# A change to a kernel

A Trainium2 kernel in raw Bass. Each change is traced through the code before it is run; then its result is given, and at the end why.

## The inputs

From the reference program:

~~~python
kernel_name = 'mk_cond_resid_d4_seqx_r4_4a759b'
~~~

The reference program's inputs, by name, type and shape:

~~~text
x: float32 [8, 256, 1024]
condB_thresholds: float32 [8]
condB_deltas: float32 [8]
condB_zeropoints: float32 [8]
itok_B_3_7: int32 [8]
itok_B_0_2: int32 [8]
L1_cond_weight: float32 [8, 1024, 1024]
L2_cond_W: float32 [1024, 1024]
L2_cond_lora_A: float32 [5, 1024, 32]
L2_cond_lora_B_w: float32 [1024, 32]
L3_cond_A: float32 [8, 1024, 16]
L3_cond_B: float32 [8, 16, 1024]
~~~

## The kernel

This version passes the check below.

~~~python
import concourse.bass as bass
from concourse import mybir
from contextlib import ExitStack
def quantised_residual_adapter_stack(nc, x, params, w1, w2t, w2n, b3t, b2n, b2r, a3, la, ids_b, ids_a,
                                     own_rows, low_scale, ident, out, e_dram, g_dram):
    f32, f32r, bf16, i16 = mybir.dt.float32, mybir.dt.float32r, mybir.dt.bfloat16, mybir.dt.int16
    ALU = mybir.AluOpType
    ACT = mybir.ActivationFunctionType
    P = 128
    B, _, KT, T = x.shape
    OT = KT
    G = params.shape[2]
    NA = w1.shape[0]
    NL = la.shape[0]
    R2 = b2n.shape[2]
    R3 = a3.shape[0] // NA
    R = R2 + R3
    D = KT * P
    HALF = KT // 2
    CH = HALF * T
    TOP_LEVEL = 63.0
    MAGIC = 1.5 * 2.0 ** 23
    PAIRS = OT // 2
    OUT_BANKS = 2
    STEPS = 2 * G
    MASKS = STEPS - 2
    DUP = 64
    EH = NA * R2 // P
    LAST = B - 1
    TQ, MK = 4, 2
    ctx = ExitStack()
    with ctx:
        def sb(name, shape, dt=f32):
            return ctx.enter_context(nc.sbuf_tensor(name, shape, dt))
        def pb(name):
            return ctx.enter_context(nc.psum_tensor(name, [P, 512], f32))
        def sem(name):
            return ctx.enter_context(nc.semaphore(name))
        def chunk(t, c):
            return t[:, c * HALF:(c + 1) * HALF, :].rearrange("p k t -> p (k t)")
        xin = sb("xin", [P, KT, T])
        x1 = sb("x1", [P, KT, T])
        x2 = sb("x2", [P, 2, 2 * T])
        x2h = sb("x2h", [P, KT, T], f32r)
        x2l = sb("x2l", [P, KT, T], f32r)
        outb = sb("outb", [P, PAIRS, 2 * T])
        w1b = sb("w1b", [P, OT, KT * P])
        w2h = sb("w2h", [P, OT, KT * P], f32r)
        w2l = sb("w2l", [P, OT, KT * P], f32r)
        stage = sb("stage", [P, 2, KT * P])
        absx = sb("absx", [P, CH])
        tq = sb("tq", [P, TQ, CH])
        uq = sb("uq", [P, 2, CH])
        mask = sb("mask", [P, MK, CH], bf16)
        y = sb("y", [P, CH])
        par = sb("par", [P, 3, G])
        top = sb("top", [P, 8])
        negtop = sb("negtop", [P, 8])
        rdelta = sb("rdelta", [P, G])
        ylow = sb("ylow", [P, G])
        yhigh = sb("yhigh", [P, G])
        magic = sb("magic", [P, 1])
        top_spare = sb("top_spare", [P, 2])
        lscale = sb("lscale", [P, 1])
        ua = sb("ua", [P, D])
        uhh = sb("uhh", [P, D], f32r)
        ul0 = sb("ul0", [P, D], f32r)
        va = sb("va", [P, KT, R2])
        vg = sb("vg", [P, KT, R3])
        vh = sb("vh", [P, KT, P], f32r)
        vl = sb("vl", [P, KT, P], f32r)
        lowh = sb("lowh", [P, T], f32r)
        lows = sb("lows", [P, T], f32r)
        ycut = uq[:, 1, :]
        b3s = chunk(x1, 1).rearrange("p (k r) -> p k r", k=KT)
        a3s = outb[:, 0:2, :].rearrange("p j t -> p (j t)")
        b2s = outb[:, 2, 0:KT * R2].rearrange("p (k r) -> p k r", k=KT)
        rows = outb[:, 2, KT * R2:KT * R2 + NA]
        eye = outb[:, 3, 0:P]
        gsb = ua[:, :].rearrange("p (a k r) -> p a k r", a=NA, k=KT)
        b2rep = stage[:, 1, :]
        w2g = w1b
        dmask = va[:, :, :].rearrange("p k r -> p (k r)").rearrange("p (a r) -> p a r", a=NA)
        e_place = [x2[:, 0, :], x2[:, 1, :], outb[:, 0, :], outb[:, 1, :]]
        x2_bank = [pb(f"x2_bank{i}") for i in range(PAIRS)]
        out_bank = [pb(f"out_bank{i}") for i in range(OUT_BANKS)]
        low_bank = pb("low_bank")
        de_bank = pb("de_bank")
        e_bank = [x2_bank[PAIRS - 2], x2_bank[PAIRS - 1], low_bank, de_bank]
        par_in = sem("par_in")
        x_in = [sem(f"x_in{c}") for c in range(2)]
        w1_in = [sem(f"w1_in{j}") for j in range(OT // 2)]
        ua_zero = sem("ua_zero")
        b_in = sem("b_in")
        small_in = sem("small_in")
        w2g_in = [sem(f"w2g_in{j}") for j in range(KT // 2)]
        stage_in = [sem(f"stage_in{c}") for c in range(2)]
        u_in = sem("u_in")
        v_in = sem("v_in")
        store_done = [sem(f"store_done{c}") for c in range(2)]
        pads = sem("pads")
        par_step = sem("par_step")
        negtop_ready = sem("negtop_ready")
        abs_ready = sem("abs_ready")
        t_ready = sem("t_ready")
        mask_ready = sem("mask_ready")
        u_ready = sem("u_ready")
        clamped = sem("clamped")
        y_ready = sem("y_ready")
        y_cut = sem("y_cut")
        x1_ready = sem("x1_ready")
        pair_done = sem("pair_done")
        x2_ready = sem("x2_ready")
        out_ready = sem("out_ready")
        e_out = sem("e_out")
        diag_ready = sem("diag_ready")
        x2h_ready = sem("x2h_ready")
        x2l_ready = sem("x2l_ready")
        vh_ready = sem("vh_ready")
        vl_ready = sem("vl_ready")
        uh_ready = sem("uh_ready")
        ul_ready = sem("ul_ready")
        low_done = sem("low_done")
        lowh_ready = sem("lowh_ready")
        lows_ready = sem("lows_ready")
        d_done = sem("d_done")
        dmask_ready = sem("dmask_ready")
        g_tiles = sem("g_tiles")
        g_ready = sem("g_ready")
        e_done = sem("e_done")
        e_ready = sem("e_ready")
        w2h_ready = sem("w2h_ready")
        w2l_ready = sem("w2l_ready")
        block = ctx.enter_context(nc.Block())
        def group_of(s):
            return G - 1 - s % G
        def selections(b, s):
            return MASKS * b + s - s // G
        def x2_pairs(n):
            return PAIRS + n
        def out_pairs(n):
            return OUT_BANKS + n
        @block.sync
        def _(sp):
            def load_x(b, c):
                cut = slice(c * HALF, (c + 1) * HALF)
                sp.dma_start(xin[:, cut, :], x[bass.ds(b, 1), :, cut, :].rearrange("b p k t -> (b p) k t")) \
                    .then_inc(x_in[c], 16)
            def load_w1(a, j):
                sp.dma_start(w1b[:, 2 * j:2 * j + 2, :],
                             w1[bass.ds(a, 1), :, 2 * j:2 * j + 2, :].rearrange("a p j n -> (a p) j n")) \
                    .then_inc(w1_in[j], 16)
            def load_u(a):
                for r in (0, DUP):
                    sp.dma_start(ua[r:r + R2, :], e_dram[bass.ds(a, 1)].rearrange("a r n -> (a r) n")) \
                        .then_inc(u_in, 16)
                    sp.dma_start(ua[r + R2:r + R, :], a3[bass.ds(a * R3, R3), :]).then_inc(u_in, 16)
            def load_v(a, lab):
                sp.dma_start(va[:, :, :], la[bass.ds(lab, 1)].rearrange("a p k r -> (a p) k r")) \
                    .then_inc(v_in, 16)
                sp.dma_start(vg[:, :, :], g_dram[bass.ds(a, 1)].rearrange("a p k r -> (a p) k r")) \
                    .then_inc(v_in, 16)
            def ids_of(b):
                a = sp.value_load(ids_a[0:1, bass.ds(b, 1)], min_val=0, max_val=NA - 1)
                lab = sp.value_load(ids_b[0:1, bass.ds(b, 1)], min_val=0, max_val=NL - 1)
                return a, lab
            def store(b, c):
                sp.dma_start(out[bass.ds(b, 1), :, 2 * c:2 * c + 2, :].rearrange("b p j t -> (b p) j t"),
                             outb[:, 2 * c:2 * c + 2, :]).then_inc(store_done[c], 16)
            def load_w2g(i):
                sp.dma_start(w2g[:, i:i + 2, :], w2n[i:i + 2].rearrange("i p n -> p i n")).then_inc(w2g_in[i // 2], 16)
            sp.dma_start(par[:, :, :], params[:, :, :]).then_inc(par_in, 16)
            load_x(0, 0)
            for dst, src in ((b3s, b3t), (b2s, b2n), (eye, ident), (rows, own_rows)):
                sp.dma_start(dst, src).then_inc(b_in, 16)
            load_x(0, 1)
            load_w2g(0)
            for dst, src in ((lscale[:, :], low_scale), (a3s, a3), (b2rep, b2r)):
                sp.dma_start(dst, src).then_inc(small_in, 16)
            for i in range(2, KT, 2):
                load_w2g(i)
            a0, lab0 = ids_of(0)
            def store_e(e, done):
                h, n = divmod(e, 2)
                sp.wait_ge(e_ready, e + 1)
                sp.dma_start(e_dram.rearrange("(h a) r n -> h (a r) n", h=EH)[h, :, n * 512:(n + 1) * 512],
                             e_place[e]).then_inc(done, 16)
            def load_w2(i):
                sp.dma_start(stage[:, i % 2, :], w2t[i, :, :]).then_inc(stage_in[i % 2], 16)
            load_w2(0)
            for j in range(PAIRS):
                sp.wait_ge(g_tiles, 2 * (j + 1))
                load_w1(a0, j)
            sp.wait_ge(g_ready, 2)
            sp.dma_start(g_dram.rearrange("a p k r -> p a k r"), gsb[:, :, :, :]).then_inc(store_done[0], 16)
            sp.wait_ge(x1_ready, 1)
            load_x(1, 0)
            sp.wait_ge(e_done, 2 * EH)
            load_w2(1)
            for e in range(2 * EH - 1):
                store_e(e, e_out)
            store_e(2 * EH - 1, store_done[1])
            for i in range(2, OT):
                if i == OT // 2:
                    sp.wait_ge(x1_ready, 2)
                    load_x(1, 1)
                sp.wait_ge(w2l_ready, i - 1)
                load_w2(i)
                if i == 2:
                    sp.wait_ge(store_done[0], 16)
                    sp.wait_ge(store_done[1], 16)
                    sp.wait_ge(e_out, 16 * (2 * EH - 1))
                    load_v(a0, lab0)
                    sp.wait_ge(ua_zero, 1)
                    load_u(a0)
            def next_batch(b, ahead):
                a, lab = ids_of(b + 1)
                for j in range(PAIRS):
                    sp.wait_ge(pair_done, 2 * PAIRS * b + j + 1)
                    load_w1(a, j)
                if ahead:
                    sp.wait_ge(x1_ready, 2 * (b + 1) + 1)
                    load_x(b + 2, 0)
                sp.wait_ge(vl_ready, 4 * (b + 1))
                sp.wait_ge(ul_ready, b + 1)
                load_v(a, lab)
                load_u(a)
                for c in range(2):
                    sp.wait_ge(out_ready, out_pairs(PAIRS * b + 2 * c + 2))
                    store(b, c)
                if ahead:
                    sp.wait_ge(x1_ready, 2 * (b + 1) + 2)
                    load_x(b + 2, 1)
            with sp.Fori(0, LAST - 1) as b:
                next_batch(b, True)
            next_batch(LAST - 1, False)
            for j in range(PAIRS):
                sp.wait_ge(out_ready, out_pairs(PAIRS * LAST + j + 1))
                sp.dma_start(out[LAST, :, j, :], outb[:, j, :]).then_inc(store_done[j // 2], 16)
            for c in range(2):
                sp.wait_ge(store_done[c], 16 * (B + 2))
        @block.gpsimd
        def _(pool):
            nc.gpsimd.memset(vh[:, :, :].bitcast(f32), 0.0).then_inc(pads, 1)
            nc.gpsimd.memset(vl[:, :, :].bitcast(f32), 0.0).then_inc(pads, 1)
            nc.gpsimd.memset(ul0[:, :].bitcast(f32), 0.0).then_inc(pads, 1)
            pool.wait_ge(b_in, 64)
            for o in range(OT):
                pool.wait_ge(stage_in[o % 2], 16 * (o // 2 + 1))
                diag = stage[:, o % 2, o * P:(o + 1) * P]
                nc.gpsimd.tensor_tensor(diag, diag, eye, ALU.add).then_inc(diag_ready, 1)
                pool.wait_ge(diag_ready, o + 1)
                nc.gpsimd.tensor_scalar(w2h[:, o, :], stage[:, o % 2, :], 1.0, None, ALU.mult) \
                    .then_inc(w2h_ready, 1)
                pool.wait_ge(w2h_ready, o + 1)
                nc.gpsimd.tensor_tensor(w2l[:, o, :], stage[:, o % 2, :], w2h[:, o, :].bitcast(f32),
                                        ALU.subtract).then_inc(w2l_ready, 1)
                if o == 0:
                    pool.wait_ge(store_done[0], 16)
                    nc.gpsimd.memset(ua[:, :], 0.0).then_inc(ua_zero, 1)
        D_AT, G_AT, E_AT = 9, (10, 12), (12, 13, 14, 14)
        FIRST, SECOND, LATER = range(3)
        ACT_V, DVE_V = 2, 3
        ACT_U, DVE_U = 4, (8, 5, 5)
        ACT_X2, DVE_X2 = ((5, 6, 7, 8), (6, 7, 8, 9), (8, 9, 10, 10)), ((4, 5, 6, 7), (5, 6, 7, 8), (7, 8, 9, 9))
        ACT_LOW, DVE_LOW = (9, 10, 12), (9, 9, 12)
        ACT_OUT = ((10, 12, STEPS + 3, STEPS + 5), (12, 13, STEPS + 3, STEPS + 5), (14, 15, STEPS + 3, STEPS + 5))
        @block.scalar
        def _(act):
            def multiple(b, s, first=False):
                c, g = s // G, group_of(s)
                if s % G == 0:
                    act.wait_ge(x_in[c], 16 * (b + 1))
                if not (first and s < TQ):
                    act.wait_ge(clamped, STEPS * b + s - TQ + 1)
                nc.scalar.activation(tq[:, s % TQ, :], chunk(xin, c), ACT.Identity, bias=magic[:, 0:1],
                                     scale=rdelta[:, g:g + 1]).then_inc(t_ready, 1)
            def exceeds(b, s, first=False):
                c, g = s // G, group_of(s)
                if s % G == 1:
                    if not (first and c == 0):
                        act.wait_ge(y_cut, 2 * b + c)
                    nc.scalar.activation(absx[:, :], chunk(xin, c), ACT.Abs).then_inc(abs_ready, 1)
                    act.wait_ge(abs_ready, 2 * b + c + 1)
                if s % G:
                    if first and s == 1:
                        act.wait_ge(negtop_ready, 1)
                    if not (first and s <= MK):
                        act.wait_ge(y_ready, selections(b, s - MK))
                    nc.scalar.activation(mask[:, s % MK, :], absx[:, :], ACT.Relu,
                                         bias=negtop[:, g:g + 1], scale=1.0).then_inc(mask_ready, 1)
            def quantiser(b, s, first=False):
                multiple(b, s, first)
                if s >= 2:
                    exceeds(b, s - 2, first)
                elif not first:
                    exceeds(b - 1, s - 2 + STEPS)
            def round_x2(b, j):
                act.wait_ge(x2_ready, x2_pairs(PAIRS * b + j + 1))
                nc.scalar.activation(x2h[:, 2 * j:2 * j + 2, :].rearrange("p k t -> p (k t)"),
                                     x2[:, j % 2, :], ACT.Copy).then_inc(x2h_ready, 1)
            def round_v(b, first):
                act.wait_ge(v_in, 32 * (b + 1))
                if not first:
                    act.wait_ge(low_done, b)
                for c in (0, DUP):
                    nc.scalar.activation(vh[:, :, c:c + R2], va[:, :, :], ACT.Copy).then_inc(vh_ready, 1)
                    nc.scalar.activation(vh[:, :, c + R2:c + R], vg[:, :, :], ACT.Copy).then_inc(vh_ready, 1)
            def round_u(b, first):
                act.wait_ge(u_in, 64 * (b + 1))
                if not first:
                    act.wait_ge(pair_done, 2 * PAIRS * b)
                nc.scalar.activation(uhh[:, :], ua[:, :], ACT.Copy).then_inc(uh_ready, 1)
            def round_low(b):
                act.wait_ge(low_done, b + 1)
                nc.scalar.activation(lowh[:, :], low_bank[:, 0:T], ACT.Copy, scale=lscale[:, 0:1]) \
                    .then_inc(lowh_ready, 1)
                nc.scalar.activation(lows[0:DUP, :], low_bank[0:DUP, 0:T], ACT.Copy,
                                     scale=lscale[0:DUP, 0:1]).then_inc(lowh_ready, 1)
            def finish_out(b, j):
                if j % 2 == 0:
                    act.wait_ge(store_done[j // 2], 16 * (b + 1))
                act.wait_ge(pair_done, 2 * PAIRS * b + PAIRS + j + 1)
                nc.scalar.activation(outb[:, j, :], out_bank[j % OUT_BANKS][:, :], ACT.Copy) \
                    .then_inc(out_ready, 1)
            def adapters_part(s):
                if s == D_AT:
                    act.wait_ge(b_in, 64)
                    act.wait_ge(d_done, 1)
                    for a in range(NA):
                        nc.scalar.activation(dmask[:, a, :], de_bank[:, 0:R2], ACT.Copy,
                                             scale=rows[:, a:a + 1]).then_inc(dmask_ready, 1)
                for h in range(2):
                    if s == G_AT[h]:
                        act.wait_ge(g_tiles, HALF * (h + 1))
                        nc.scalar.activation(gsb[:, :, h * HALF:(h + 1) * HALF, :],
                                             out_bank[h][:, :].rearrange("p (i a r) -> p a i r", i=HALF, a=NA),
                                             ACT.Copy).then_inc(g_ready, 1)
                for e in range(2 * EH):
                    if s == E_AT[e]:
                        act.wait_ge(e_done, e + 1 if e < 2 else 2 * EH)
                        nc.scalar.activation(e_place[e], e_bank[e][:, :], ACT.Copy).then_inc(e_ready, 1)
            act.wait_ge(par_step, 1)
            nc.scalar.activation(negtop[:, :], top[:, :], ACT.Copy, scale=-1.0).then_inc(negtop_ready, 1)
            act.wait_ge(par_step, 6)
            for s in range(STEPS):
                quantiser(0, s, True)
                adapters_part(s)
            quantiser(1, 0)
            quantiser(1, 1)
            act.wait_ge(pads, 4)
            def batch(b, slots, kind=LATER, before=LATER):
                for s in range(2, STEPS + 2):
                    if s < 2 + slots:
                        quantiser(b + 1 + s // STEPS, s % STEPS)
                    elif slots:
                        exceeds(b + 1, s - 2)
                    if s == ACT_V:
                        round_v(b, kind == FIRST)
                    if s == ACT_U:
                        round_u(b, kind == FIRST)
                    for j in range(PAIRS):
                        if s == ACT_X2[kind][j]:
                            round_x2(b, j)
                    if s == ACT_LOW[kind]:
                        round_low(b)
                    for j in range(PAIRS):
                        if s == ACT_OUT[kind][j]:
                            finish_out(b, j)
                        elif kind != FIRST and s == ACT_OUT[before][j] - STEPS:
                            finish_out(b - 1, j)
            batch(0, STEPS, FIRST)
            batch(1, STEPS, SECOND, FIRST)
            with act.Fori(2, LAST - 1) as b:
                batch(b, STEPS)
            batch(LAST - 1, STEPS - 2)
            batch(LAST, 0)
            for j in range(PAIRS):
                if ACT_OUT[LATER][j] >= STEPS + 2:
                    finish_out(LAST, j)
        @block.vector
        def _(dve):
            def value(b, s):
                g = group_of(s)
                dve.wait_ge(t_ready, STEPS * b + s + 1)
                nc.vector.tensor_scalar(tq[:, s % TQ, :], tq[:, s % TQ, :], -MAGIC, par[:, 1, g:g + 1],
                                        ALU.add, ALU.mult).then_inc(u_ready, 1)
            def clamp(b, s, first=False):
                g = group_of(s)
                dve.wait_ge(u_ready, STEPS * b + s + 1)
                if s % G == 1 and not (first and s == 1):
                    dve.wait_ge(x1_ready, 2 * b + s // G)
                clamped_y = uq[:, s % 2, :] if s % G else y[:, :]
                nc.vector.tensor_scalar(clamped_y, tq[:, s % TQ, :], ylow[:, g:g + 1], yhigh[:, g:g + 1],
                                        ALU.max, ALU.min).then_inc(clamped, 1)
            def await_selection(b, s, first=False):
                if s % G:
                    dve.wait_ge(clamped, STEPS * b + s + 1)
                    dve.wait_ge(mask_ready, selections(b, s))
                    if not (first and s == 1):
                        dve.wait_ge(y_ready, selections(b, s - 1))
            def select(s):
                if s % G:
                    nc.vector.copy_predicated(y[:, :], mask[:, s % MK, :].bitcast(i16), uq[:, s % 2, :]) \
                        .then_inc(y_ready, 1)
            def cut_y(b, c):
                dve.wait_ge(y_ready, selections(b, G * (c + 1) - 1))
                nc.vector.scalar_tensor_tensor(ycut, absx[:, :], top[:, G - 1:G], y[:, :],
                                               ALU.is_gt, ALU.mult).then_inc(y_cut, 1)
            def add_y(b, c):
                dve.wait_ge(y_cut, 2 * b + c + 1)
                nc.vector.tensor_tensor(chunk(x1, c), chunk(xin, c), ycut, ALU.add).then_inc(x1_ready, 1)
            def quantiser(b, s, first=False, meanwhile=None, after_select=None, before_add=None):
                def back(n):
                    return (b, s - n) if s >= n else None if first else (b - 1, s - n + STEPS)
                to_clamp, to_select = back(1), back(2)
                ends_chunk = s % G == 1 and to_select is not None
                if ends_chunk and not meanwhile:
                    await_selection(*to_select, first)
                value(b, s)
                if ends_chunk and meanwhile:
                    await_selection(*to_select, first)
                    meanwhile()
                if to_select and not ends_chunk:
                    await_selection(*to_select, first)
                if to_clamp and not ends_chunk:
                    clamp(*to_clamp, first)
                    if meanwhile:
                        meanwhile()
                if to_select:
                    select(to_select[1])
                if after_select:
                    after_select()
                if ends_chunk:
                    chunk_before = (to_select[0], to_select[1] // G)
                    cut_y(*chunk_before)
                    dve.wait_ge(y_cut, 2 * chunk_before[0] + chunk_before[1] + 1)
                    clamp(*to_clamp)
                    if before_add:
                        before_add()
                    add_y(*chunk_before)
            def flush(b):
                await_selection(b, STEPS - 2)
                clamp(b, STEPS - 1)
                select(STEPS - 2)
                await_selection(b, STEPS - 1)
                select(STEPS - 1)
                cut_y(b, 1)
                add_y(b, 1)
            def finish_x2(b, j):
                dve.wait_ge(pair_done, 2 * PAIRS * b + j + 1)
                if j >= 2:
                    dve.wait_ge(x2l_ready, PAIRS * b + j - 1)
                nc.vector.tensor_tensor(x2[:, j % 2, :], x2_bank[j][:, :],
                                        x1[:, 2 * j:2 * j + 2, :].rearrange("p k t -> p (k t)"), ALU.add) \
                    .then_inc(x2_ready, 1)
            def split_x2(b, j):
                dve.wait_ge(x2h_ready, PAIRS * b + j + 1)
                pair = slice(2 * j, 2 * j + 2)
                nc.vector.tensor_tensor(x2l[:, pair, :].rearrange("p k t -> p (k t)"), x2[:, j % 2, :],
                                        x2h[:, pair, :].rearrange("p k t -> p (k t)").bitcast(f32),
                                        ALU.subtract).then_inc(x2l_ready, 1)
            def split_v(b):
                dve.wait_ge(vh_ready, 4 * (b + 1))
                for c in (0, DUP):
                    for src, lo, hi in ((va, c, c + R2), (vg, c + R2, c + R)):
                        nc.vector.tensor_tensor(vl[:, :, lo:hi], src[:, :, :], vh[:, :, lo:hi].bitcast(f32),
                                                ALU.subtract).then_inc(vl_ready, 1)
            def split_u(b):
                dve.wait_ge(uh_ready, b + 1)
                nc.vector.tensor_tensor(ul0[0:DUP, :], ua[0:DUP, :], uhh[0:DUP, :].bitcast(f32),
                                        ALU.subtract).then_inc(ul_ready, 1)
            def split_low(b):
                dve.wait_ge(lowh_ready, 2 * (b + 1))
                nc.vector.scalar_tensor_tensor(lows[DUP:P, :], low_bank[DUP:P, 0:T], lscale[DUP:P, 0:1],
                                               lowh[DUP:P, :].bitcast(f32), ALU.mult, ALU.subtract) \
                    .then_inc(lows_ready, 1)
            nc.vector.memset(magic[:, :], MAGIC).then_inc(pads, 1)
            dve.wait_ge(par_in, 16)
            nc.vector.max(top[:, :], par[:, 0, :]).then_inc(par_step, 1)
            nc.vector.reciprocal(rdelta[:, :], par[:, 1, :]).then_inc(par_step, 1)
            nc.vector.tensor_scalar(ylow[:, :], par[:, 2, :], -1.0, None, ALU.mult).then_inc(par_step, 1)
            nc.vector.tensor_scalar(yhigh[:, :], par[:, 2, :], -1.0, TOP_LEVEL, ALU.mult, ALU.add) \
                .then_inc(par_step, 1)
            dve.wait_ge(par_step, 4)
            nc.vector.tensor_tensor(ylow[:, :], ylow[:, :], par[:, 1, :], ALU.mult).then_inc(par_step, 1)
            nc.vector.tensor_tensor(yhigh[:, :], yhigh[:, :], par[:, 1, :], ALU.mult).then_inc(par_step, 1)
            nc.vector.memset(top_spare[:, 0:1], 0.0).then_inc(x2_ready, PAIRS)
            nc.vector.memset(top_spare[:, 1:2], 0.0).then_inc(out_ready, OUT_BANKS)
            dve.wait_ge(par_step, 6)
            for s in range(STEPS):
                quantiser(0, s, True)
            quantiser(1, 0)
            def batch(b, steps, kind=LATER):
                for s in range(1, STEPS + 1):
                    if s == DVE_V:
                        split_v(b)
                    if s == DVE_U[kind]:
                        split_u(b)
                    low = s == DVE_LOW[kind]
                    if low and kind != SECOND:
                        split_low(b)
                    pairs = [j for j in range(PAIRS) if s == DVE_X2[kind][j]]
                    if s < 1 + steps:
                        extras = {"before_add": lambda: split_low(b)} if low and kind == SECOND else {}
                        if pairs:
                            finish_x2(b, pairs[0])
                            extras["meanwhile"] = lambda: split_x2(b, pairs[0])
                        if len(pairs) == 2:
                            extras["after_select"] = lambda: finish_x2(b, pairs[1])
                            extras["before_add"] = lambda: split_x2(b, pairs[1])
                        quantiser(b + 1 + s // STEPS, s % STEPS, **extras)
                    else:
                        for j in pairs:
                            finish_x2(b, j)
                            split_x2(b, j)
            batch(0, STEPS, FIRST)
            batch(1, STEPS, SECOND)
            with dve.Fori(2, LAST - 1) as b:
                batch(b, STEPS)
            batch(LAST - 1, STEPS - 1)
            flush(LAST)
            batch(LAST, 0)
        @block.tensor
        def _(pe):
            pe.wait_ge(b_in, 64)
            for k in range(KT):
                last = nc.tensor.matmul(de_bank[:, 0:R2], b3s[:, k, :], b2s[:, k, :],
                                        start=(k == 0), stop=(k == KT - 1))
            last.then_inc(d_done, 1)
            def adapters_e(e):
                per = P // R2
                h, n = divmod(e, 2)
                half = slice(n * 512, (n + 1) * 512)
                nc.tensor.matmul(e_bank[e][:, :], eye, b2rep[:, half], start=True, stop=False)
                nc.tensor.matmul(e_bank[e][:, :], dmask[:, h * per:(h + 1) * per, :].rearrange("p a r -> p (a r)"),
                                 a3s[:, half], start=False, stop=True).then_inc(e_done, 1)
            for i in range(KT):
                if i % 2 == 0:
                    pe.wait_ge(w2g_in[i // 2], 16)
                into = out_bank[i // HALF][:, (i % HALF) * P:(i % HALF + 1) * P]
                nc.tensor.matmul(into, eye, b3s[:, i, :], start=True, stop=False)
                for o in range(OT):
                    last = nc.tensor.matmul(into, w2g[:, i, o * P:(o + 1) * P], b3s[:, o, :],
                                            start=False, stop=(o == OT - 1))
                last.then_inc(g_tiles, 1)
            pe.wait_ge(dmask_ready, NA)
            pe.wait_ge(small_in, 48)
            for e in range(2 * EH):
                adapters_e(e)
            def product(b, o, tiles):
                into = out_bank[o // 2 % OUT_BANKS][:, (o % 2) * T:(o % 2 + 1) * T]
                for k in tiles:
                    cut = slice(k * P, (k + 1) * P)
                    for i, (w, xs) in enumerate(((w2h, x2h), (w2l, x2h), (w2h, x2l))):
                        nc.tensor.matmul(into, w[:, o, cut], xs[:, k, :], start=(o % 2 == 0 and k == 0 and i == 0),
                                         stop=False, skip_group_check=True)
            def v_x2(tiles):
                for k in tiles:
                    for i, (v, xs) in enumerate(((vh, x2h), (vl, x2h), (vh, x2l))):
                        last = nc.tensor.matmul(low_bank[:, 0:T], v[:, k, :], xs[:, k, :],
                                                start=(k == 0 and i == 0), stop=(k == KT - 1 and i == 2),
                                                skip_group_check=True)
                return last
            def u_low(j):
                for q in (2 * j, 2 * j + 1):
                    into = out_bank[j % OUT_BANKS][:, (q % 2) * T:(q % 2 + 1) * T]
                    cut = slice(q * P, (q + 1) * P)
                    nc.tensor.matmul(into, uhh[:, cut], lows[:, :], start=False, stop=False, skip_group_check=True)
                    last = nc.tensor.matmul(into, ul0[:, cut], lows[:, :], start=False, stop=True,
                                            skip_group_check=True)
                last.then_inc(pair_done, 1)
            def batch(b, w2_comes=False):
                for c in range(2):
                    pe.wait_ge(x1_ready, 2 * b + c + 1)
                    for o in range(OT):
                        j = o // 2
                        if c == 0 and o % 2 == 0:
                            pe.wait_ge(w1_in[j], 16 * (b + 1))
                            pe.wait_ge(x2_ready, PAIRS * b + j + 1)
                            if w2_comes and j >= PAIRS - 2:
                                pe.wait_ge(e_ready, j - (PAIRS - 2) + 1)
                        for k in range(c * HALF, (c + 1) * HALF):
                            last = nc.tensor.matmul(x2_bank[j][:, (o % 2) * T:(o % 2 + 1) * T],
                                                    w1b[:, o, k * P:(k + 1) * P], x1[:, k, :],
                                                    start=(o % 2 == 0 and k == 0), stop=(k == KT - 1),
                                                    skip_group_check=True)
                        if c == 1 and o % 2 == 1:
                            last.then_inc(pair_done, 1)
                pe.wait_ge(vl_ready, 4 * (b + 1))
                for pairs in (range(PAIRS - 2), range(PAIRS - 2, PAIRS - 1), range(PAIRS - 1, PAIRS)):
                    tiles = range(2 * pairs[0], 2 * pairs[-1] + 2)
                    pe.wait_ge(x2l_ready, PAIRS * b + pairs[-1] + 1)
                    v_part = v_x2(tiles)
                    if pairs[0] == 0:
                        pe.wait_ge(out_ready, PAIRS * b + 1)
                    for o in range(2):
                        if w2_comes:
                            pe.wait_ge(w2l_ready, o + 1)
                        product(b, o, tiles)
                    if pairs[-1] == PAIRS - 1:
                        v_part.then_inc(low_done, 1)
                for o in range(2, OT):
                    if o % 2 == 0:
                        pe.wait_ge(out_ready, PAIRS * b + o // 2 + 1)
                    if w2_comes:
                        pe.wait_ge(w2l_ready, o + 1)
                    product(b, o, range(KT))
                    if o == 2:
                        pe.wait_ge(lows_ready, b + 1)
                        pe.wait_ge(ul_ready, b + 1)
                        u_low(0)
                    elif o % 2 == 1:
                        u_low(o // 2)
            pe.wait_ge(g_ready, 2)
            batch(0, True)
            with pe.Fori(1, B) as b:
                batch(b)
def kernel(**inputs):
    import numpy as np
    import concourse.bacc as bacc
    from concourse.bass_utils import run_bass_kernel_spmd
    P = 128
    x = np.asarray(inputs["x"])
    B, T, D = x.shape
    KT = D // P
    w1 = np.asarray(inputs["L1_cond_weight"])
    w2 = np.asarray(inputs["L2_cond_W"])
    la = np.asarray(inputs["L2_cond_lora_A"])
    b2 = np.asarray(inputs["L2_cond_lora_B_w"])
    a3 = np.asarray(inputs["L3_cond_A"])
    b3 = np.asarray(inputs["L3_cond_B"])
    NA, NL, R2, R3 = w1.shape[0], la.shape[0], la.shape[2], a3.shape[2]
    params = np.stack([np.asarray(inputs[n]) for n in
                       ("condB_thresholds", "condB_deltas", "condB_zeropoints")])
    row = np.arange(P)
    arrays = {
        "x": x.reshape(B, T, KT, P).transpose(0, 3, 2, 1),
        "params": np.broadcast_to(params, (P,) + params.shape),
        "w1": w1.reshape(NA, KT, P, KT, P).transpose(0, 4, 1, 3, 2).reshape(NA, P, KT, D),
        "w2t": w2.reshape(KT, P, KT, P).transpose(0, 3, 2, 1).reshape(KT, P, D),
        "w2n": w2.reshape(KT, P, KT, P).transpose(2, 1, 0, 3).reshape(KT, P, D),
        "b3t": b3.reshape(NA * R3, KT, P).transpose(2, 1, 0),
        "b2n": b2.reshape(KT, P, R2).transpose(1, 0, 2),
        "b2r": np.tile(b2.T, (P // R2, 1)),
        "a3": a3.transpose(0, 2, 1).reshape(NA * R3, D),
        "la": la.reshape(NL, KT, P, R2).transpose(0, 2, 1, 3),
        "ids_b": np.asarray(inputs["itok_B_0_2"]).reshape(1, B),
        "ids_a": np.asarray(inputs["itok_B_3_7"]).reshape(1, B),
        "own_rows": (row[:, None] // R3 == np.arange(NA)).astype(np.float32),
        "ident": np.eye(P, dtype=np.float32),
        "low_scale": np.where(row % 64 < R2, 0.5, 1.0).astype(np.float32)[:, None],
    }
    arrays = {n: np.ascontiguousarray(a) for n, a in arrays.items()}
    nc = bacc.Bacc("TRN2", target_bir_lowering=False, num_devices=1)
    args = {n: nc.dram_tensor(n, a.shape, mybir.dt.from_np(a.dtype), kind="ExternalInput").ap()
            for n, a in arrays.items()}
    args["out"] = nc.dram_tensor("out", (B, P, KT // 2, 2 * T), mybir.dt.float32, kind="ExternalOutput").ap()
    args["e_dram"] = nc.dram_tensor("e_dram", (NA, R2, D), mybir.dt.float32, kind="Internal").ap()
    args["g_dram"] = nc.dram_tensor("g_dram", (NA, P, KT, R3), mybir.dt.float32, kind="Internal").ap()
    quantised_residual_adapter_stack(nc, **args)
    r = run_bass_kernel_spmd(nc, [arrays], core_ids=[0])
    got = np.asarray(r.results[0]["out"]).reshape(B, P, KT, T)
    return np.ascontiguousarray(got.transpose(0, 3, 2, 1).reshape(B, T, D))
~~~

## The check

Each version is built for the chip and then run in the instruction-level simulator with its race detector on. The run must end, and the outputs must be finite and agree with the reference within bounds. A version can fail by a data race, a semaphore race, a deadlock, NaN or inf, wrong values, a read of memory that it has not written, or a refusal by the build. The simulator fills memory that was never written with NaN and refuses most reads of bytes that still belong to an earlier tile. The race detector takes semaphore waits and drains, with what follows from them, as order. Queue order serves between TensorE's matmuls and transposes, except in the row-tile case below; on another engine it does not order a compute instruction's write after an earlier compute instruction's read, whatever the distance. It also counts as data races, when nothing orders them, two engines on one PSUM bank and 32-partition quadrant, reads included; two matmuls from different row tiles of one tiling mode into one bank and quadrant; and two Pool instructions in which different Q7 cores both read or both write the same 16 partitions, the cores being counted from each operand's start partition. A wait on an engine's compute instruction covers its earlier compute instructions. Most reads of SBUF or PSUM bytes last written under another tensor's name are refused, padding included.

## Change 1, to the kernel above

~~~diff
--- before.py
+++ after.py
@@ -75,18 +75,18 @@
         b3s = chunk(x1, 1).rearrange("p (k r) -> p k r", k=KT)
         a3s = outb[:, 0:2, :].rearrange("p j t -> p (j t)")
         b2s = outb[:, 2, 0:KT * R2].rearrange("p (k r) -> p k r", k=KT)
-        rows = outb[:, 2, KT * R2:KT * R2 + NA]
+        dmask = outb[:, 2, KT * R2:KT * R2 + NA * R2].rearrange("p (a r) -> p a r", a=NA)
         eye = outb[:, 3, 0:P]
         gsb = ua[:, :].rearrange("p (a k r) -> p a k r", a=NA, k=KT)
-        b2rep = stage[:, 1, :]
+        b2rep = x2[:, :, :].rearrange("p j t -> p (j t)")
         w2g = w1b
-        dmask = va[:, :, :].rearrange("p k r -> p (k r)").rearrange("p (a r) -> p a r", a=NA)
-        e_place = [x2[:, 0, :], x2[:, 1, :], outb[:, 0, :], outb[:, 1, :]]
+        rows = outb[:, 3, P:P + NA]
+        e_place = [outb[:, e % 3, :] for e in range(2 * EH)]
         x2_bank = [pb(f"x2_bank{i}") for i in range(PAIRS)]
         out_bank = [pb(f"out_bank{i}") for i in range(OUT_BANKS)]
         low_bank = pb("low_bank")
         de_bank = pb("de_bank")
-        e_bank = [x2_bank[PAIRS - 2], x2_bank[PAIRS - 1], low_bank, de_bank]
+        e_bank = [low_bank, de_bank] + out_bank
         par_in = sem("par_in")
         x_in = [sem(f"x_in{c}") for c in range(2)]
         w1_in = [sem(f"w1_in{j}") for j in range(OT // 2)]
@@ -140,6 +140,9 @@
             return PAIRS + n
         def out_pairs(n):
             return OUT_BANKS + n
+        ACT_W2 = (11, 14, 16, 17, STEPS + 4, STEPS + 5, STEPS + 7, STEPS + 8)
+        ACT_E = (STEPS + 2, STEPS + 2, STEPS + 3, STEPS + 5)
+        SP_E = (3, 3, 4, 4)
         @block.sync
         def _(sp):
             def load_x(b, c):
@@ -195,22 +198,21 @@
             sp.dma_start(g_dram.rearrange("a p k r -> p a k r"), gsb[:, :, :, :]).then_inc(store_done[0], 16)
             sp.wait_ge(x1_ready, 1)
             load_x(1, 0)
-            sp.wait_ge(e_done, 2 * EH)
             load_w2(1)
-            for e in range(2 * EH - 1):
-                store_e(e, e_out)
-            store_e(2 * EH - 1, store_done[1])
+            sp.wait_ge(store_done[0], 16)
+            load_v(a0, lab0)
             for i in range(2, OT):
                 if i == OT // 2:
                     sp.wait_ge(x1_ready, 2)
                     load_x(1, 1)
                 sp.wait_ge(w2l_ready, i - 1)
                 load_w2(i)
-                if i == 2:
-                    sp.wait_ge(store_done[0], 16)
+                for e in range(2 * EH):
+                    if i == SP_E[e]:
+                        store_e(e, e_out if e < 2 * EH - 1 else store_done[1])
+                if i == SP_E[-1]:
                     sp.wait_ge(store_done[1], 16)
                     sp.wait_ge(e_out, 16 * (2 * EH - 1))
-                    load_v(a0, lab0)
                     sp.wait_ge(ua_zero, 1)
                     load_u(a0)
             def next_batch(b, ahead):
@@ -249,19 +251,16 @@
                 pool.wait_ge(stage_in[o % 2], 16 * (o // 2 + 1))
                 diag = stage[:, o % 2, o * P:(o + 1) * P]
                 nc.gpsimd.tensor_tensor(diag, diag, eye, ALU.add).then_inc(diag_ready, 1)
-                pool.wait_ge(diag_ready, o + 1)
-                nc.gpsimd.tensor_scalar(w2h[:, o, :], stage[:, o % 2, :], 1.0, None, ALU.mult) \
-                    .then_inc(w2h_ready, 1)
                 pool.wait_ge(w2h_ready, o + 1)
                 nc.gpsimd.tensor_tensor(w2l[:, o, :], stage[:, o % 2, :], w2h[:, o, :].bitcast(f32),
                                         ALU.subtract).then_inc(w2l_ready, 1)
                 if o == 0:
                     pool.wait_ge(store_done[0], 16)
                     nc.gpsimd.memset(ua[:, :], 0.0).then_inc(ua_zero, 1)
-        D_AT, G_AT, E_AT = 9, (10, 12), (12, 13, 14, 14)
+        D_AT, G_AT = 9, (10, 12)
         FIRST, SECOND, LATER = range(3)
         ACT_V, DVE_V = 2, 3
-        ACT_U, DVE_U = 4, (8, 5, 5)
+        ACT_U, DVE_U = (7, 4, 4), (8, 5, 5)
         ACT_X2, DVE_X2 = ((5, 6, 7, 8), (6, 7, 8, 9), (8, 9, 10, 10)), ((4, 5, 6, 7), (5, 6, 7, 8), (7, 8, 9, 9))
         ACT_LOW, DVE_LOW = (9, 10, 12), (9, 9, 12)
         ACT_OUT = ((10, 12, STEPS + 3, STEPS + 5), (12, 13, STEPS + 3, STEPS + 5), (14, 15, STEPS + 3, STEPS + 5))
@@ -317,6 +316,9 @@
                     .then_inc(lowh_ready, 1)
                 nc.scalar.activation(lows[0:DUP, :], low_bank[0:DUP, 0:T], ACT.Copy,
                                      scale=lscale[0:DUP, 0:1]).then_inc(lowh_ready, 1)
+            def round_w2(o):
+                act.wait_ge(diag_ready, o + 1)
+                nc.scalar.activation(w2h[:, o, :], stage[:, o % 2, :], ACT.Copy).then_inc(w2h_ready, 1)
             def finish_out(b, j):
                 if j % 2 == 0:
                     act.wait_ge(store_done[j // 2], 16 * (b + 1))
@@ -336,10 +338,17 @@
                         nc.scalar.activation(gsb[:, :, h * HALF:(h + 1) * HALF, :],
                                              out_bank[h][:, :].rearrange("p (i a r) -> p a i r", i=HALF, a=NA),
                                              ACT.Copy).then_inc(g_ready, 1)
+                w2_and_e(s)
+            def w2_and_e(s):
                 for e in range(2 * EH):
-                    if s == E_AT[e]:
-                        act.wait_ge(e_done, e + 1 if e < 2 else 2 * EH)
+                    if s == ACT_E[e]:
+                        act.wait_ge(e_done, 2 * EH)
+                        if e == 3:
+                            act.wait_ge(e_out, 16)
                         nc.scalar.activation(e_place[e], e_bank[e][:, :], ACT.Copy).then_inc(e_ready, 1)
+                for o in range(OT):
+                    if s == ACT_W2[o]:
+                        round_w2(o)
             act.wait_ge(par_step, 1)
             nc.scalar.activation(negtop[:, :], top[:, :], ACT.Copy, scale=-1.0).then_inc(negtop_ready, 1)
             act.wait_ge(par_step, 6)
@@ -347,7 +356,9 @@
                 quantiser(0, s, True)
                 adapters_part(s)
             quantiser(1, 0)
+            w2_and_e(STEPS)
             quantiser(1, 1)
+            w2_and_e(STEPS + 1)
             act.wait_ge(pads, 4)
             def batch(b, slots, kind=LATER, before=LATER):
                 for s in range(2, STEPS + 2):
@@ -357,11 +368,13 @@
                         exceeds(b + 1, s - 2)
                     if s == ACT_V:
                         round_v(b, kind == FIRST)
-                    if s == ACT_U:
+                    if s == ACT_U[kind]:
                         round_u(b, kind == FIRST)
                     for j in range(PAIRS):
                         if s == ACT_X2[kind][j]:
                             round_x2(b, j)
+                    if kind == FIRST:
+                        w2_and_e(STEPS + s)
                     if s == ACT_LOW[kind]:
                         round_low(b)
                     for j in range(PAIRS):
@@ -544,10 +557,6 @@
                     last = nc.tensor.matmul(into, w2g[:, i, o * P:(o + 1) * P], b3s[:, o, :],
                                             start=False, stop=(o == OT - 1))
                 last.then_inc(g_tiles, 1)
-            pe.wait_ge(dmask_ready, NA)
-            pe.wait_ge(small_in, 48)
-            for e in range(2 * EH):
-                adapters_e(e)
             def product(b, o, tiles):
                 into = out_bank[o // 2 % OUT_BANKS][:, (o % 2) * T:(o % 2 + 1) * T]
                 for k in tiles:
@@ -578,8 +587,6 @@
                         if c == 0 and o % 2 == 0:
                             pe.wait_ge(w1_in[j], 16 * (b + 1))
                             pe.wait_ge(x2_ready, PAIRS * b + j + 1)
-                            if w2_comes and j >= PAIRS - 2:
-                                pe.wait_ge(e_ready, j - (PAIRS - 2) + 1)
                         for k in range(c * HALF, (c + 1) * HALF):
                             last = nc.tensor.matmul(x2_bank[j][:, (o % 2) * T:(o % 2 + 1) * T],
                                                     w1b[:, o, k * P:(k + 1) * P], x1[:, k, :],
@@ -587,7 +594,15 @@
                                                     skip_group_check=True)
                         if c == 1 and o % 2 == 1:
                             last.then_inc(pair_done, 1)
+                    if w2_comes and c == 0:
+                        pe.wait_ge(dmask_ready, NA)
+                        pe.wait_ge(small_in, 48)
+                        pe.wait_ge(g_ready, 2)
+                        for e in range(2 * EH):
+                            adapters_e(e)
                 pe.wait_ge(vl_ready, 4 * (b + 1))
+                if w2_comes:
+                    pe.wait_ge(e_ready, 2 * EH)
                 for pairs in (range(PAIRS - 2), range(PAIRS - 2, PAIRS - 1), range(PAIRS - 1, PAIRS)):
                     tiles = range(2 * pairs[0], 2 * pairs[-1] + 2)
                     pe.wait_ge(x2l_ready, PAIRS * b + pairs[-1] + 1)
@@ -612,7 +627,6 @@
                         u_low(0)
                     elif o % 2 == 1:
                         u_low(o // 2)
-            pe.wait_ge(g_ready, 2)
             batch(0, True)
             with pe.Fori(1, B) as b:
                 batch(b)
~~~

### Trace

1. The hunks, in order.
- Views: `rows` moves to `outb[:, 3, P:P + NA]`; `dmask` moves from `va` to `outb[:, 2, ...]`; `b2rep` moves from `stage[:, 1]` to `x2`. `e_place` becomes outb slots 0, 1, 2, 0; `e_bank` becomes low, de, out0, out1.
- Constants `ACT_W2`, `ACT_E`, `SP_E` are added.
- SP: the `e_done` wait goes, `load_v` comes earlier, and the E stores move into the `i` loop at 3, 3, 4, 4, with `load_u` after the last.
- Pool: the `w2h` rounding is removed, leaving a wait on `w2h_ready`.
- ACT: `round_w2`, `w2_and_e`, a wait `e_out` >= 16 before E copy 3, and `ACT_U` 7 for the first batch.
- PE: `adapters_e` moves between the two halves of batch 0, and an `e_ready` wait of 4 is added.

2. Sizes. Four `e_bank` entries and `n * 512` give EH = 2 and D = 1024, so KT = OT = 8. The x2 add against a 512-wide bank gives T = 256. The old `dmask` view of `va` (KT*R2 values as NA*R2) gives NA = 8, R2 = 32; `gsb` filling `ua` gives R3 = 16. `nc.vector.max` gives eight values and `top[:, G-1:G]` is the last threshold, so G = 8 is taken and STEPS = 16. `ACT_W2` is (11, 14, 16, 17, 20, 21, 23, 24) and `ACT_E` is (18, 18, 19, 21). No allocation grows.

3. Do the new views overlap? In outb slot 2, `b2s` is 0:256 and `dmask` 256:512. In slot 3, `eye` is 0:128 and `rows` 128:136. `rows` is still loaded under `b_in`, which ACT waits at 64 before writing `dmask`. `b2rep` fills `x2`'s 1024 values, and PE waits `small_in` 48. All are views of their own tensors, so no name changes between write and read. They do not collide.

4. Is `x2` overwritten while PE still needs `b2rep`? `finish_x2(0, 0)` waits `pair_done` >= 1. That increment is on a c = 1 matmul, issued after `adapters_e`, and TensorE matmuls complete in program order. Closed by that wait.

5. PSUM. E matmuls write low, de, out0 and out1. `de_bank`'s earlier reader is the `dmask` copies, covered by `dmask_ready` 8. The readers of out0 and out1 are the `gsb` copies, covered by `g_ready` 2. ACT then copies the banks after `e_done` 4, and PE waits `e_ready` 4 before `v_x2` and `product`. The x2 banks are no longer E banks, so the deleted waits there lose nothing. No two engines meet in a bank.

6. W2 rounding. `diag_ready` o+1 precedes ACT's read of `stage`; `w2h_ready` o+1 precedes Pool's subtract; `w2l_ready` i-1 precedes reloading the slot. ACT copying float32 SBUF to an f32r tile is the form already used for `x2h`. For o = 0, 3 and 7 each wait names exactly that tile's increment. This closes.

7. Deadlock? At ACT step 14, `round_w2(1)` needs `load_w2(1)`, behind `x1_ready` 1 (DVE step 9) and `g_ready` 2 (ACT step 12). Step 17 needs `load_w2(3)`, behind `w2l_ready` 2, fed by step 14. Step 18 waits `e_done` 4, which needs `x1_ready` 1, w1 and `dmask`, all earlier. Step 20 needs `load_w2(4)`: SP first passes `store_e(0)` and `store_e(1)` (`e_ready` 2, step 18), then `x1_ready` 2 and `w2l_ready` 3. Step 21 copies E3 before `round_w2(5)`; `load_w2(5)` follows `store_e(3)`, which needs only that copy. Steps 23 and 24 need `w2l_ready` 5 and 6, fed by steps 20 and 21. `round_u` at batch step 7 needs `load_u`, issued in i = 4. DVE at batch step 4 waits for `x2h_ready` 1 from ACT step 5, whose `clamped` and `y_ready` conditions come from earlier DVE steps. No cycle.

8. `load_v` early: `va` is no longer `dmask`, and `g_dram` is read after `store_done[0]` 16. `load_u` follows `e_out` 48 and `store_done[1]` 16, so every E store has landed, and `ua_zero` 1 orders the memset. Closed.

9. The E copies into outb. E0, E1 and E2 overwrite `a3s`, `b2s` and `dmask` after `e_done` 4, when all their PE reads are done. E3 goes to `outb[:, 0, :]`, the source of `store_e(0)`, so store 0 must have finished reading. The guard is:
`if e == 3: act.wait_ge(e_out, 16)`
Which increments reach `e_out`? `store_e(e, e_out if e < 2 * EH - 1 else store_done[1])` sends stores 0, 1 and 2 there, 16 each. At i = 3 SP issues store 0 and then store 1, with only `e_ready` 2 between, which ACT grants at step 18. Nothing waits for store 0 before store 1. Store 2 is issued at i = 4, with `e_ready` 3 given at step 19, also before ACT's wait at step 21.

10. Does `e_out` >= 16 then mean store 0? Does the shared SP queue perhaps help? The Trainium skill's DMA page says completion is not FIFO per issuing engine, that a DMA's 16 comes from up to 16 engines finishing independently, and that two DMAs in flight sharing one semaphore can fill each other's count; it asks for one semaphore per in-flight slot. So 10 from store 0 and 6 from store 1 meet the wait, with part of store 0 still reading outb slot 0.

11. Does another chain cover store 0 before E3's copy? ACT's intervening waits in steps 18 to 21 are on `v_in`, `e_done`, `clamped`, `y_ready`, `x2_ready`, `diag_ready` and `x_in`. `load_w2(4)` is issued after stores 0 and 1, but no SP wait on `e_out` comes before it; the only one is the wait for 48, after store 3. No chain covers it. The earlier text waited on `e_out` only for its full 48, which no subset can meet.

12. Remaining place: `finish_out(0, 0)` writes outb slot 0 while store 3 might read it. `pair_done` there follows `ul_ready`, `u_in`, `load_u`, and so `store_done[1]` 16 and `e_out` 48. Closed. Slot 3's `eye` is overwritten only after the last pair, whose products waited `w2l_ready` 8, so Pool's reads are done.

13. Weighing. The single fault is the wait of 16 on `e_out` with two or three stores of 16 in flight. It exists whatever the timing, because the issue order puts store 1 right behind store 0 with no wait. Its consequence would be ACT overwriting slot 0 under store 0's read, a data race, but the first thing to be met is a wait that different increments can satisfy. A semaphore race is forecast; a report of the outb slot 0 overwrite as a data race is the next likely.

Verdict before the run: it fails with a semaphore race (chance of passing: 8 in 100).

### Result

The version passed the check.

## Why change 1 passed

A near version deadlocked:

~~~text
DeadlockException: Deadlock detected!
simulate(): machine quiescent with 14 timeline(s) still parked — deadlock:
  Core 0: ACT waits for PL, PL waits for SP, SP waits for ACT.
  The program has branches, so an instruction said to be still to come may never run.
  Core 0: ACT is stuck at I-561 (Activation, kernel.py:321): diag_ready (Sem135) is 5 and must be >= 6. PL I-422 (TensorTensor, kernel.py:253) would add 1, but PL is stuck at it; 2 more instructions would add to it.
  Core 0: PL is stuck at I-422 (TensorTensor, kernel.py:253): stage_in1 (Sem115) is 32 and must be >
~~~

From that version to this one:

~~~diff
--- before.py
+++ after.py
@@ -341,7 +341,4 @@
                 w2_and_e(s)
             def w2_and_e(s):
-                for o in range(OT):
-                    if s == ACT_W2[o]:
-                        round_w2(o)
                 for e in range(2 * EH):
                     if s == ACT_E[e]:
@@ -350,4 +347,7 @@
                             act.wait_ge(e_out, 16)
                         nc.scalar.activation(e_place[e], e_bank[e][:, :], ACT.Copy).then_inc(e_ready, 1)
+                for o in range(OT):
+                    if s == ACT_W2[o]:
+                        round_w2(o)
             act.wait_ge(par_step, 1)
             nc.scalar.activation(negtop[:, :], top[:, :], ACT.Copy, scale=-1.0).then_inc(negtop_ready, 1)
~~~

The tightest place is slot 21 of ACT, where `ACT_E` puts E copy 3 and `ACT_W2` puts `round_w2(5)`. That copy feeds `store_e(3)`, which SP issues at `i == 4`, before `load_w2(5)`. In `w2_and_e` the E loop now stands before the `round_w2` loop, so `e_ready` reaches 4 first.

The near version had the loops the other way round. ACT stuck at `diag_ready` 5 is `round_w2(5)`, which needs 6. Pool stuck at `stage_in1` 32 lacks `load_w2(5)`. SP waits for ACT, likely in `store_e(3)` at `e_ready` 4. The rule is a cyclic wait, from code and message.

The reuse of outb slot 0 also holds. ACT passes `round_w2(4)` at slot 20, so `diag_ready` is 5 and `stage_in[0]` is 48: `load_w2(4)` has completed, and SP queued it after stores 0 and 1. The DMA page says that, on one engine's queue, a later descriptor's completion means earlier ones have finished reading. Both transfers span 128 rows, so likely all 16 engines. Which order the checker credited, this chain or `e_out`, is not shown.

On a chip. No chip run of this version is shown, and a pass in the simulator leaves that open.

The trace in hindsight. Step 11 went wrong: "No chain covers it." It saw that `load_w2(4)` follows stores 0 and 1, but looked only for an SP wait on `e_out`. It did not follow that load's completion through `stage_in[0]` 48 and `diag_ready` 5 to ACT's slot 20, before the copy at 21; the slots were printed in `ACT_W2` and `ACT_E`. Its list of ACT's waits in slots 18 to 21 is also off: `x_in` is waited on at slots 16 and 24, and the waits on `y_cut` and `abs_ready` at slot 19 are missing.

Step 10's 10 + 6 split is a fair reading of the page for `e_out` alone, but not at the point where ACT tests it: store 0's reads are then over. Step 13 therefore forecast a fault from one wait taken in isolation, and assumed that the checker would report it. The run reported no semaphore race.

Step 7 was right about slot 21 and named the order that the near version lacked.

To carry over. When a wait on a shared DMA semaphore looks too weak for the reuse of a buffer that the earlier DMA reads, follow the other waits the same engine has already passed to a later DMA on the same queue and the same SDMA engines. When one slot holds both a producer and a wait, check their order against the issuing queue.
